# A change to a kernel

A Trainium2 kernel in Tile. Each change is traced through the code before it is run; then its result is given, and at the end why.

## The reference

~~~python
import numpy as np
import jax
import jax.numpy as jnp
def _softmax(x, axis=-1):
    return jax.nn.softmax(x, axis=axis)
def _gelu(x):
    return jax.nn.gelu(x, approximate=True)
def _silu(x):
    return jax.nn.silu(x)
def _sigmoid(x):
    return jax.nn.sigmoid(x)
def _layernorm(x, axis=-1, eps=1e-05):
    m = jnp.mean(x, axis=axis, keepdims=True)
    v = jnp.var(x, axis=axis, keepdims=True)
    return (x - m) / jnp.sqrt(v + eps)
def _scatter_add(tgt, idx, src, axis=0):
    return tgt.at[idx].add(src)
def _segment_sum(src, seg, n):
    return jax.ops.segment_sum(src, seg, n)
kernel_name = 'mk_gnn_resnorm_d1_gnn_r8_304728'
def setup_inputs(seed: int=0):
    np.random.seed(seed)
    _w = jnp.asarray
    def _rec_inputs():
        import jax
        import jax.numpy as jnp
        _gk = jax.random.key(seed)
        x = -0.000202 + 1 * jax.random.normal(jax.random.fold_in(_gk, 1), (12500, 64), jnp.float32)
        src = jax.random.randint(jax.random.fold_in(_gk, 2), (400000,), 0, 12500, jnp.int32)
        dst = jax.random.randint(jax.random.fold_in(_gk, 3), (400000,), 0, 12500, jnp.int32)
        _o = jnp.argsort(dst, stable=True)
        src = src[_o]
        dst = dst[_o]
        edge_attr_16 = 0.000196303 + 1.00016 * jax.random.normal(jax.random.fold_in(_gk, 11), (400000, 16), jnp.float32)
        return (x, src, dst, edge_attr_16)
    x, src, dst, edge_attr_16 = _rec_inputs()
    def _L0_gnn_setup():
        import jax, jax.numpy as jnp
        import numpy as np
        N_NODES = 12500
        N_EDGES = 200000
        HIDDEN = 64
        EDGE_DIM = 16
        key = jax.random.key(seed)
        ks = jax.random.split(key, 9)
        x = jax.random.normal(ks[0], (N_NODES, HIDDEN), dtype=jnp.float32)
        edge_index = jax.random.randint(ks[1], (2, N_EDGES), 0, N_NODES, dtype=jnp.int32)
        edge_attr = jax.random.normal(ks[2], (N_EDGES, EDGE_DIM), dtype=jnp.float32)
        s1 = 1.0 / np.sqrt(HIDDEN * 2 + EDGE_DIM)
        s2 = 1.0 / np.sqrt(HIDDEN)
        s3 = 1.0 / np.sqrt(HIDDEN * 2)
        W1 = jax.random.uniform(ks[3], (HIDDEN * 2 + EDGE_DIM, HIDDEN), jnp.float32, -s1, s1)
        b1 = jax.random.uniform(ks[4], (HIDDEN,), jnp.float32, -s1, s1)
        W2 = jax.random.uniform(ks[5], (HIDDEN, HIDDEN), jnp.float32, -s2, s2)
        b2 = jax.random.uniform(ks[6], (HIDDEN,), jnp.float32, -s2, s2)
        W3 = jax.random.uniform(ks[7], (HIDDEN * 2, HIDDEN), jnp.float32, -s3, s3)
        b3 = jax.random.uniform(ks[8], (HIDDEN,), jnp.float32, -s3, s3)
        return {'x': x, 'edge_index': edge_index, 'edge_attr': edge_attr, 'W1': W1, 'b1': b1, 'W2': W2, 'b2': b2, 'W3': W3, 'b3': b3}
    _L0_gnn_all = _L0_gnn_setup()
    _L0_gnn_in = {k: v for k, v in _L0_gnn_all.items() if k in ('W1', 'b1', 'W2', 'b2', 'W3', 'b3')}
    del _L0_gnn_all
    return {'x': x, 'src': src, 'dst': dst, 'edge_attr_16': edge_attr_16, 'L0_gnn_W1': _L0_gnn_in['W1'], 'L0_gnn_b1': _L0_gnn_in['b1'], 'L0_gnn_W2': _L0_gnn_in['W2'], 'L0_gnn_b2': _L0_gnn_in['b2'], 'L0_gnn_W3': _L0_gnn_in['W3'], 'L0_gnn_b3': _L0_gnn_in['b3']}
def reference(x, src, dst, edge_attr_16, L0_gnn_W1, L0_gnn_b1, L0_gnn_W2, L0_gnn_b2, L0_gnn_W3, L0_gnn_b3):
    import jax
    import jax.numpy as jnp
    def _L0_gnn_ref(x, edge_index, edge_attr, W1, b1, W2, b2, W3, b3):
        import jax, jax.numpy as jnp
        import numpy as np
        N_NODES = 12500
        N_EDGES = 200000
        HIDDEN = 64
        EDGE_DIM = 16
        src, dst = (edge_index[0], edge_index[1])
        m_in = jnp.concatenate([x[src], x[dst], edge_attr], axis=-1)
        h = jax.nn.silu(m_in @ W1 + b1)
        messages = jax.nn.silu(h @ W2 + b2)
        agg = jax.ops.segment_sum(messages, dst, num_segments=x.shape[0])
        node_in = jnp.concatenate([x, agg], axis=-1)
        return jax.nn.silu(node_in @ W3 + b3)
    edge_index = jnp.stack([src, dst])
    x = _layernorm(x + _L0_gnn_ref(x, edge_index, edge_attr_16, L0_gnn_W1, L0_gnn_b1, L0_gnn_W2, L0_gnn_b2, L0_gnn_W3, L0_gnn_b3), axis=-1)
    return x
_drawn_inputs = setup_inputs
def setup_inputs(seed=0):
    import zlib
    import numpy as np
    out = dict(_drawn_inputs(seed))
    spreads = {}
    factors = {}
    for name, (base, spread) in spreads.items():
        noise = np.random.default_rng([zlib.crc32(name.encode()), seed]).standard_normal(out[name].shape)
        drawn = base * np.exp(spread * noise) if base else spread * noise
        out[name] = jnp.asarray(drawn.astype(out[name].dtype))
    for name, factor in factors.items():
        out[name] = (out[name] * factor).astype(out[name].dtype)
    return out
~~~

## The kernel

This version passes the check below. Parts that the changes do not touch are left out, as marked.

~~~python
from contextlib import ExitStack
import concourse.bass as bass
import concourse.tile as tile
from concourse import mybir
from concourse.bass import ds
from concourse.masks import make_identity
from concourse._compat import with_exitstack
F32 = mybir.dt.float32
BF16 = mybir.dt.bfloat16
I32 = mybir.dt.int32
U8 = mybir.dt.uint8
AF = mybir.ActivationFunctionType
OP = mybir.AluOpType
AX = mybir.AxisListType
PSUM = bass.MemoryType.PSUM
DRAM = bass.MemoryType.DRAM
ENG = mybir.EngineType
P = 128
G = 4
CT = 24
OT = 8
S = 48
SCT = 240
AHEAD = 3
SECOND = 2
THIRD = 4
LAST = 6
RAW = 12
# ... lines 29 to 40 stand in the diff
@with_exitstack
def kernel_body(
    ctx: ExitStack,
    tc: tile.TileContext,
    x: bass.AP,
    xt: bass.AP,
# ... lines 47 to 52 stand in the diff
    attr_2: bass.AP,
    base: bass.AP,
    w1: bass.AP,
    b1: bass.AP,
    w2: bass.AP,
    b2: bass.AP,
    w3: bass.AP,
    b3: bass.AP,
    out: bass.AP,
    edges: int,
):
    nc = tc.nc
    N, D = x.shape
    const = ctx.enter_context(tc.tile_pool(name="const", bufs=1))
    dram = ctx.enter_context(tc.tile_pool(name="dram", bufs=1, space=DRAM))
    pa = dram.tile([N, D], F32, name="pa")
    badi = const.tile([1, 1], I32, name="badi")
    ident = const.tile([P, P], F32, name="ident")
    make_identity(nc, ident)
# ... lines 72 to 89 stand in the diff
    fast = ctx.enter_context(tc.tile_pool(name="fast", bufs=1))
    scp = ctx.enter_context(tc.tile_pool(name="scp", bufs=3))
    srcs = {}
    def sources(k, part=None):
        n = min(SCT, TILES - k * SCT)
        if k not in srcs:
            srcs[k] = scp.tile([P, SCT], I32, name="sc")
        p = part or slice(0, n)
        nc.sync.dma_start(srcs[k][:, p], src_c[:, k * SCT + p.start:k * SCT + p.stop])
    sources(0, slice(0, CT))
    bi = fast.tile([1, NO], I32, name="bi")
# ... lines 101 to 108 stand in the diff
    w1d = const.tile([P, P], F32, name="w1d")
    nc.vector.memset(w1d, 0.0)
    w2d = const.tile([P, P], F32, name="w2d")
    nc.vector.memset(w2d, 0.0)
    w3s = const.tile([P, D], F32, name="w3s")
    for s in range(2):
        h = slice(s * D, (s + 1) * D)
# ... lines 116 to 121 stand in the diff
    resident(0)
    for s in range(2):
        h = slice(s * D, (s + 1) * D)
        nc.scalar.dma_start(w2d[h, h], w2)
    resident(XC)
# ... lines 127 to 129 left out
    for s in range(3):
        part = const.tile([1, 2, D], BF16, name=f"part{s}")
        nc.vector.tensor_copy(part, left)
        if s < 2:
            nc.vector.tensor_tensor(left, left, part, op=OP.subtract)
        nc.scalar.dma_start(b2p[s:s + 1], part)
    b2r = const.tile([3, OT, D], BF16, name="b2r")
# ... lines 137 to 144 left out
    mis = ctx.enter_context(tc.tile_pool(name="mis", bufs=2, space=PSUM))
    def table(c):
        n = min(8 * P, N - c)
        ps = mis.tile([P, 8, D], F32, name="mm")
        k = (n + P - 1) // P
        for i in range(k):
            o = c + i * P
            nc.tensor.matmul(ps[:, i, :], xs[0:D, o:o + P], w1ab[:, 0, :], start=True, stop=True)
        j = c // (8 * P) % RB
        t = v[:, 2 * j:2 * j + 2].rearrange("p a i d -> p (a i) d")
        nc.scalar.copy(t[:, :k], ps[:, :k])
        f = n // P
        if f:
# ... lines 158 to 164 stand in the diff
    nc.gpsimd.iota(rowi, pattern=[[1, S]], base=0, channel_multiplier=0)
    coli = fast.tile([P, 1], I32, name="coli")
    nc.gpsimd.iota(coli, pattern=[[0, 1]], base=0, channel_multiplier=1)
    half = fast.tile([P, 2], I32, name="half")
    nc.vector.tensor_scalar(half[:, 0:1], coli, 1, None, op0=OP.arith_shift_right)
    nc.vector.tensor_scalar(half[:, 1:2], coli, 1, None, op0=OP.bitwise_and)
    colf = fast.tile([P, 2], F32, name="colf")
    nc.vector.tensor_copy(colf, half)
    mask = fast.tile([P, P], F32, name="mask")
    nc.vector.memset(mask[:, :D], 0.0)
    nc.vector.memset(mask[:, D:], 1.0)
    nc.vector.tensor_scalar(mask, mask, colf[:, 1:2], None, op0=OP.is_equal)
    wb = fast.tile([P, NO], F32, name="wb")
    wps = ctx.enter_context(tc.tile_pool(name="wps", bufs=1, space=PSUM))
    wrow = wps.tile([P, 512], F32, name="wrow")
    row = wrow[:, :S]
    nc.vector.tensor_copy(row, rowi)
    pb = mis.tile([P, NO], F32, name="mm")
    nc.tensor.matmul(pb, ones, bf, start=True, stop=True)
# ... lines 184 to 198 stand in the diff
    xrs = []
    for k in range(3):
        t = fast.tile([D + 1, 2 * S], F32, name=f"xr{k}")
        nc.vector.memset(t[D:], 1.0)
        xrs.append(t)
    xw = []
    for k in range(3):
        t = fast.tile([P, P], F32, name=f"xw{k}")
        nc.vector.memset(t, 0.0)
        for q in range(2):
            nc.sync.dma_start(t[E + q * A:E + (q + 1) * A, q * D:(q + 1) * D], w1[2 * D:2 * D + A, :])
        xw.append(t)
    octs = []
    for c in range(-(-TILES // CT)):
        t1 = min(TILES, (c + 1) * CT)
        octs += [(c, t, min(OT, t1 - t), t == c * CT, t + OT >= t1) for t in range(c * CT, t1, OT)]
    with tc.tile_pool(name="gat", bufs=AHEAD + 2) as gat, \
            tc.tile_pool(name="hot", bufs=2) as hot, \
            tc.tile_pool(name="ehp", bufs=THIRD + 3) as ehp, \
            tc.tile_pool(name="work", bufs=SECOND + 1) as work, \
            tc.tile_pool(name="msg", bufs=THIRD - SECOND + 1) as msg, \
            tc.tile_pool(name="ps1", bufs=2, space=PSUM) as ps1, \
# ... lines 221 to 266 stand in the diff
            o = RAW + -(-2 * P * (len(rpairs) + 1) // ROWS) + 1
            if o >= len(octs) - 1:
                break
            rpairs.append(o)
        single, rindex, rowreg = {}, {}, []
        pab = pa[:, :].bitcast(U8).rearrange("n d -> (n d)")
        def rows(o):
            lo = (o - RAW) * ROWS
            j, e0 = lo // (2 * P), lo % (2 * P)
            if o < RAW or j >= len(rpairs):
                return
            if e0 == 0:
                single[rpairs[j]] = rx.tile([P, 2, D], F32, name="rx")
            t = single[rpairs[j]].bitcast(U8)
            if o % 2 == 0:
                _, rowreg[:] = nc.values_load_multi_w_load_instructions(
                    rindex[j][0:1, e0:e0 + 2 * ROWS], engines=(ENG.SP,), min_val=0, max_val=4 * D * (N - 1),
                    skip_runtime_bounds_check_because="src names a node")
            for e in range(e0, e0 + ROWS):
                r = rowreg.pop(0)
                nc.sync.dma_start(t[e % P:e % P + 1, e // P, :], pab[ds(r, 4 * D)].rearrange("(o n) -> o n", o=1))
        def rbegun(o):
            j = (o - RAW) * ROWS // (2 * P)
            return o >= RAW and (o - RAW) * ROWS % (2 * P) == 0 and j < len(rpairs), j
        def rload(o):
# ... lines 292 to 315 stand in the diff
        def gather(o):
            c, t0, n, first, last = octs[o]
            ga = gat.tile([P, OT, D], F32, name="ga")
            sc = srcs[t0 // SCT][:, t0 % SCT:]
# ... lines 320 to 326 stand in the diff
                    in_offset=bass.IndirectOffsetOnAxis(ap=sc[:, i:i + 1], axis=0))
# ... lines 328 to 336 stand in the diff
        def window_load(o):
            if o % 4 == 0:
                bases(ENG.SP, o)
            xr = xrs[o % 3]
            nc.sync.dma_start(xr[:D, :].bitcast(U8), xt2b[:, ds(winreg.pop((ENG.SP, o)), 8 * S)])
            winrow[o] = xr
        def window_product(o):
            pw = mis.tile([P, P], F32, name="mm")
# ... lines 345 to 347 left out
        def window_copy(o):
            nc.vector.tensor_tensor(xw[o % 3][:E, :], winrow.pop(o)[:E, :], mask[:E, :], op=OP.mult)
        def load(c, o0=0, o1=CT // OT):
            if c not in loaded:
                loaded[c] = hot.tile([P, CT // 2 * P], F32, name="oh")
            e = slice(o0 * OT // 2 * P, o1 * OT // 2 * P)
            d = slice(c * CT // 2 * P + e.start, c * CT // 2 * P + e.stop)
            nc.sync.dma_start(loaded[c][E:, e], attr_2[:, d])
        hots = {}
# ... lines 357 to 362 stand in the diff
                                        rel[:, at:at + k * w].rearrange("p (i s) -> p i s", s=w)[:, :, None, :].to_broadcast([P, k, S, w]),
                                        op=OP.is_equal)
            k = n // 2
            compare(0, k, 0, 2)
# ... lines 367 to 370 left out
        def turn(o):
            n = octs[o][2]
            eh = hots[o][0].bitcast(BF16).rearrange("p i s (t w) -> p i (s t) w", w=2)
            ph = psh.tile([P, OT // 2, P], F32, name="ph")
            k = (n + 1) // 2
            for i in range(k):
                nc.tensor.matmul(ph[:E, i, :], eh[:, i, :, 1], identb,
                                 start=(i == 0), stop=(i == k - 1), skip_group_check=True)
            hots[o].append(ph)
        def turned(o):
            c, t0, n, first, last = octs[o]
            eh, ph = hots[o]
            e = o % 3 * OT // 2 * P
# ... lines 384 to 387 left out
        def first_layer(o):
            c, t0, n, first, last = octs[o]
            n2 = n + n % 2
            k = n2 // 2
            ga = got.pop(o)
# ... lines 393 to 402 stand in the diff
                xg = msg.tile([P, OT // 2, P], F32, name="m")
# ... lines 404 to 416 stand in the diff
            nc.scalar.activation(h[:, :k], p1[:, :k], AF.Silu)
            made[o] = h, eh
        def second_layer(o):
            c, t0, n, first, last = octs[o]
            n2 = n + n % 2
            k = n2 // 2
            h, eh = made.pop(o)
            p2 = ps2.tile([P, OT, D], F32, name="p2")
            nc.tensor.matmul(p2[:, :n2, :], one3, b2r[:, :n2, :], start=True, stop=False, skip_group_check=True)
            for i in range(k):
                nc.tensor.matmul(p2[:, 2 * i:2 * i + 2, :].rearrange("p s d -> p (s d)"), h[:, i, :], w2d,
                                 start=False, stop=(i == k - 1), skip_group_check=True)
            columns(o + 1, ENG.Activation, 1)
            m = msg.tile([P, OT, D], F32, name="m")
            nc.scalar.activation(m[:, :n2], p2[:, :n2], AF.Silu)
            made[o] = m, eh
        def add_up(o):
            c, t0, n, first, last = octs[o]
            m, eh = made.pop(o)
            pg = sums[:, o % 4, :]
            for i in range(n):
# ... lines 438 to 454 stand in the diff
            xa = nx.tile([P, G, D], F32, name="xa")
            nc.sync.dma_start(xa[:n // G], x[c:c + n, :].rearrange("(p i) d -> p i d", i=G))
            nodes.setdefault(q, {})["xa"] = xa
        acc = wrow[:, 256:256 + G * D].rearrange("p (i d) -> p i d", i=G)
        def node_begin(q, acc):
            p = groups[q][1] // G
            assert p * G == groups[q][1]
            nodes.setdefault(q, {})["acc"] = acc
            nc.tensor.matmul(acc[:p], one3[:, :p], b3r, start=True, stop=False, skip_group_check=True)
        def node_x(q, i):
            c, n = groups[q]
            xv = xs[0:D, c:c + n].rearrange("k (p i) -> k i p", i=G)
# ... lines 467 to 473 stand in the diff
            p = groups[q][1] // G
            z = nx.tile([P, G, D], F32, name="z")
            nc.scalar.activation(z[:p], nodes[q]["acc"][:p], AF.Silu)
            nodes[q]["z"] = z
        def node_add(q):
            p = groups[q][1] // G
            of = nodes.pop(q)
            nc.vector.tensor_add(v[:p, q % (2 * RB)], of["xa"][:p], of["z"][:p])
        def node_stats(q, i):
            p = groups[q][1] // G
# ... lines 484 to 490 left out
        def divide(q, i):
            p = groups[q][1] // G
            vi = v[:p, q % (2 * RB), i, :]
            j = q * G + i
            nc.vector.tensor_scalar(vi, vi, mv[:p, j, 0:1], rstd[:p, j:j + 1], op0=OP.subtract, op1=OP.mult)
# ... lines 496 to 502 stand in the diff
        todo = {}
        def later(o, f, *a):
            todo.setdefault(min(o, NO), []).append((f, a))
        early = sum(d < NCH for d in due)
        batches = [(q, min(q + RB, early - 1)) for q in range(0, early - 1, RB)]
        rest = early - 1
        for q in range(rest):
            o = lead[due[q]] + LAST - 1
            later(o - G, node_begin, q, acc)
            for i in range(G):
                later(o - G + i, node_x, q, i)
                later(o + i, node_sums, q, i)
# ... lines 515 to 520 stand in the diff
            dense = q1 == rest
            later(o, root, q0, q1)
            later(o + 1, inverse, q0, q1)
            for r in range(q1 - q0):
                for i in range(G):
                    later(o + 1 + (r if dense else G * r + i), divide, q0 + r, i)
                later(o + 1 + (r if dense else G * r + G), store, q0 + r)
        def limits():
            evi = xs.bitcast(I32)[:, :3 * NCH]
# ... lines 530 to 546 stand in the diff
            nc.vector.tensor_copy(badi, bs)
        def times(lags):
            at = {}
            for o in range(NO):
                at.setdefault(o + lags.get(NO - 1 - o, lags[None]), []).append(o)
            return at
# ... lines 553 to 558 left out
        window_product(0)
        window_copy(0)
        load(0, 0, 1)
# ... lines 562 to 571 stand in the diff
            compare_nodes(0)
            compare_nodes(1)
            turn(0)
            turned(0)
# ... lines 576 to 595 stand in the diff
                index(o + 3)
# ... lines 597 to 602 stand in the diff
                    load(octs[o + 3][0])
                if o + 3 < NO:
                    window_load(o + 3)
# ... lines 606 to 608 left out
                    window_product(o + 1)
                if o % 4 == 0 and 4 <= o < NO + 4:
                    bases(ENG.DVE, o - 4)
# ... lines 612 to 618 stand in the diff
                if o < NO:
                    first_layer(o)
                for f, a in todo.get(o, []) if o < NO else []:
                    if f is node_silu:
                        f(*a)
                if o == 0:
                    nc.vector.tensor_copy(b2r, b2p[:, 0:1, :].to_broadcast([3, OT, D]))
                if o + 1 < NO:
# ... lines 627 to 629 left out
                        window_product(o + 2)
                        window_copy(o + 2)
                    columns(o, ENG.DVE, 1)
# ... lines 633 to 645 stand in the diff
                for q in adds.get(o, []):
                    add_up(q)
                for q in seconds.get(o, []):
# ... lines 649 to 662 left out
                if o in (NO - 3, NO - 2):
                    for q in (rest,) if o == NO - 3 else range(rest + 1, NG):
                        node_begin(q, acc if q == rest else mis.tile([P, G, D], F32, name="mm"))
# ... lines 666 to 670 left out
            bad = limits()
            assert NO not in todo
# ... lines 673 to 680 left out
            verdict(bad)
# ... lines 682 to 688 left out
def general(ctx, tc, ident, x, xt, src_c, dst_c, dst_row, attr_t, w1, b1, w2, b2, w3, b3, out, edges):
    nc = tc.nc
    N, D = x.shape
    A = attr_t.shape[0]
    turns = edges // (U * P)
    assert turns * U * P == edges
    ROWS = N + P
    dram = ctx.enter_context(tc.tile_pool(name="gdram", bufs=1, space=DRAM))
    const = ctx.enter_context(tc.tile_pool(name="gconst", bufs=1))
    pa = dram.tile([N, D], F32, name="gpa")
    pb = dram.tile([N, D], F32, name="gpb")
    accs = [dram.tile([ROWS, D], F32, name=f"acc{k}") for k in range(NACC)]
    w1ab = const.tile([D, 2, D], F32, name="gw1ab")
    nc.sync.dma_start(w1ab, w1[0:2 * D, :].rearrange("(s k) m -> k s m", k=D))
    w1c = const.tile([A, D], F32, name="w1c")
    nc.sync.dma_start(w1c, w1[2 * D:2 * D + A, :])
    b1c = const.tile([D, 1], F32, name="b1c")
    nc.sync.dma_start(b1c, b1.rearrange("(k o) -> k o", o=1))
    w2b = const.tile([D + 1, D], F32, name="w2b")
    nc.sync.dma_start(w2b[0:D, :], w2)
    nc.sync.dma_start(w2b[D:D + 1, :], b2.rearrange("(o k) -> o k", o=1))
    w3x = const.tile([D, D], F32, name="gw3x")
    nc.sync.dma_start(w3x, w3[0:D, :])
    w3b = const.tile([D + 1, D], F32, name="w3b")
    nc.sync.dma_start(w3b[0:D, :], w3[D:2 * D, :])
    nc.sync.dma_start(w3b[D:D + 1, :], b3.rearrange("(o k) -> o k", o=1))
    before = const.tile([P, P], F32, name="before")
    col = const.tile([P, P], I32, name="col")
    nc.gpsimd.iota(col, pattern=[[1, P]], base=0, channel_multiplier=-1)
    nc.vector.tensor_scalar(before, col, 0.0, None, op0=OP.is_lt)
    spare = const.tile([P, 1], F32, name="spare")
    sparei = const.tile([P, 1], I32, name="sparei")
# ... lines 721 to 730 left out
    with tc.tile_pool(name="gpre", bufs=3) as pre, tc.tile_pool(name="zero", bufs=1) as zp, \
            tc.tile_pool(name="gpre_ps", bufs=4, space=PSUM) as pps:
# ... lines 733 to 750 left out
    groups = [(t, min(G, U - t)) for t in range(0, U, G)]
    with tc.tile_pool(name="turn", bufs=1) as turn, tc.tile_pool(name="ggat", bufs=GAHEAD + 2) as gat, \
            tc.tile_pool(name="gwork", bufs=2) as work, tc.tile_pool(name="sums", bufs=3) as sums, \
            tc.tile_pool(name="gps1", bufs=2, space=PSUM) as ps1, \
            tc.tile_pool(name="gps2", bufs=2, space=PSUM) as ps2, \
            tc.tile_pool(name="gps3", bufs=2, space=PSUM) as ps3:
        with tc.For_i(0, turns, 1) as it:
# ... lines 758 to 766 left out
            def gather(g):
                t0, n = groups[g]
                ga = gat.tile([P, G, D], F32, name="gga")
# ... lines 770 to 775 left out
                at = gat.tile([A, G * P], F32, name="at")
# ... lines 777 to 781 left out
            def compute(g):
                t0, n = groups[g]
                ga, gb, at, dr = got.pop(g)
# ... lines 785 to 798 left out
                p1 = ps1.tile([D, G * P], F32, name="gp1")
                nc.tensor.matmul(p1[:, :w], w1c, at[:, :w], start=True, stop=False, skip_group_check=True)
                for i in range(n):
                    c = slice(i * P, (i + 1) * P)
                    nc.tensor.matmul(p1[:, c], ga[:, i, :], ident, start=False, stop=False, skip_group_check=True)
                    nc.tensor.matmul(p1[:, c], gb[:, i, :], ident, start=False, stop=(i == n - 1),
                                     skip_group_check=True)
# ... lines 806 to 818 left out
            def scatter(g):
                t0, n = groups[g]
                s, ix = done.pop(g)
                for i in range(n):
                    nc.gpsimd.indirect_dma_start(
                        out=accs[(t0 + i) % NACC][:, :],
                        out_offset=bass.IndirectOffsetOnAxis(ap=ix[:, i:i + 1], axis=0),
                        in_=s[:, i, :], in_offset=None, compute_op=OP.add)
            for g in range(min(GAHEAD, len(groups))):
                gather(g)
            for g in range(len(groups)):
                if g + GAHEAD < len(groups):
# ... lines 831 to 834 left out
            scatter(len(groups) - 1)
    with tc.tile_pool(name="ld", bufs=3) as ld, tc.tile_pool(name="nw", bufs=3) as nw, \
            tc.tile_pool(name="np1", bufs=3, space=PSUM) as np1, \
            tc.tile_pool(name="np2", bufs=3, space=PSUM) as np2:
# ... lines 839 to 842 left out
        for k, (c, n) in enumerate(node_groups):
            xc = ld.tile([D, G * P], F32, name="gxn")
            nc.sync.dma_start(xc[:, :n], xt[:, c:c + n])
# ... lines 846 to 848 left out
            for i, p in tiles(c, n):
                r = slice(c + i * P, c + i * P + p)
                parts = []
                for q in range(NACC):
                    a = ld.tile([P, D], F32, name=f"a{q}")
                    nc.sync.dma_start(a[:p], accs[q][r, :])
                    parts.append(a)
                for q in range(1, NACC):
                    nc.vector.tensor_add(parts[0][:p], parts[0][:p], parts[q][:p])
                e = slice(i * P, i * P + p)
                nc.tensor.transpose(pt[:, e], parts[0][:p, :], ident[:p, :p])
                nc.scalar.copy(h[0:D, e], pt[:, e])
# ... lines 861 to 874 left out
        for k, (c, n) in enumerate(node_groups):
            for i, p in tiles(c, n):
                j = k * G + i
                nc.vector.tensor_scalar(v[:p, k, i, :], v[:p, k, i, :], mv[:p, j, 0:1], rstd[:p, j:j + 1],
                                        op0=OP.subtract, op1=OP.mult)
                nc.sync.dma_start(out[c + i * P:c + i * P + p, :], v[:p, k, i, :])
def kernel(x, src, dst, edge_attr_16, L0_gnn_W1, L0_gnn_b1, L0_gnn_W2, L0_gnn_b2, L0_gnn_W3, L0_gnn_b3):
    import numpy as np
    import concourse.bacc as bacc
    from concourse.bass_utils import run_bass_kernel_spmd
    x = np.ascontiguousarray(x)
# ... lines 886 to 888 left out
    assert tiles * P == e
    pad = (tiles % 2) * P
    dst = np.asarray(dst)
    chunks = -(-tiles // CT)
    more = chunks * CT * P - e
    attr_2 = np.concatenate([np.asarray(edge_attr_16), np.zeros((more, a), x.dtype)])
    attr_2 = attr_2.reshape(-1, 2, P, a).transpose(1, 3, 0, 2).reshape(2 * a, -1)
    arrays = {
        "x": x,
        "xt": np.concatenate([x, np.zeros((P, d), x.dtype)]).T,
# ... lines 899 to 904 stand in the diff
        "attr_2": attr_2,
        "base": dst[::OT * P][None],
# ... lines 907 to 913 stand in the diff
        kernel_body(tc, *args, e)
    r = run_bass_kernel_spmd(nc, [arrays], core_ids=[0])
    return r.results[0]["out_0"]
~~~

## The check

Each version is built for the chip and then run in the instruction-level simulator with its race detector on. The run must end, and the outputs must be finite and agree with the reference within bounds. A version can fail by a data race, a semaphore race, a deadlock, NaN or inf, wrong values, a read of memory that it has not written, or a refusal by the build. The simulator fills memory that was never written with NaN and refuses most reads of bytes that still belong to an earlier tile. Tile gives a tile its slot at its first write; tiles of one tag take their slots in the order in which the code first writes them, while other ready work may be reordered; a deadlock over slots is found when the kernel is built.

## Change 1, to the kernel above

~~~diff
--- before.py
+++ after.py
@@ -29,12 +29,18 @@
 BEGIN = 6
 TABLES = 7
 ACOLS = (40, 32)
-VCOLS = (32, 0, 32, 4)
+VCOLS = (32, 0, 32, 24)
 ROWS = 16
 LOADS = (16, 32)
-XADDR = 37344
+XADDR = 16640
+X2ADDR = XADDR + 50528
+AADDR = X2ADDR + 50016
+HALF = 6144
+OVER = 304
+TURN = 195
 QUIET = 6
 LAG = CT * P // 32
+AHEADS = 256
 U = 125
 NACC = 4
 GAHEAD = 2
@@ -47,6 +53,7 @@
     xt2: bass.AP,
     src_c: bass.AP,
     src_row: bass.AP,
+    src_pair: bass.AP,
     dst_c: bass.AP,
     dst_row: bass.AP,
     attr_t: bass.AP,
@@ -72,18 +79,19 @@
     identb = const.tile([P, P], BF16, name="identb")
     nc.vector.tensor_copy(identb, ident)
     with ExitStack() as inner:
-        windows(inner, tc, ident, identb, badi, pa, x, xt, xt2, src_c, src_row, dst_c, dst_row, attr_t, attr_2, base, w1, b1, w2, b2, w3, b3, out, edges)
-    flag = nc.values_load(badi[0:1, 0:1], min_val=0, max_val=2 * P,
+        windows(inner, tc, ident, identb, badi, pa, x, xt, xt2, src_c, src_row, src_pair, dst_c, dst_row, attr_t, attr_2, base, w1, b1, w2, b2, w3, b3, out, edges)
+    flag = nc.values_load(badi[0:1, 0:1], min_val=0, max_val=4 * P,
                           skip_runtime_bounds_check_because="a count of partitions")
     with tc.If(flag > 0):
         general(tc, ident, x, xt, src_c, dst_c, dst_row, attr_t, w1, b1, w2, b2, w3, b3, out, edges)
-def windows(ctx, tc, ident, identb, badi, pa, x, xt, xt2, src_c, src_row, dst_c, dst_row, attr_t, attr_2, base, w1, b1, w2, b2, w3, b3, out, edges):
+def windows(ctx, tc, ident, identb, badi, pa, x, xt, xt2, src_c, src_row, src_pair, dst_c, dst_row, attr_t, attr_2, base, w1, b1, w2, b2, w3, b3, out, edges):
     nc = tc.nc
     N, D = x.shape
     NP = xt.shape[1]
     A = attr_t.shape[0]
     TILES = edges // P
     NO = base.shape[1]
+    STEP = CT * P * N // edges
     assert 2 * (S + A) == P and N + S <= NP
     E = 2 * S
     const = ctx.enter_context(tc.tile_pool(name="fconst", bufs=1))
@@ -101,8 +109,15 @@
     nc.sync.dma_start(bi, base)
     w1ab = const.tile([D, 2, D], F32, name="w1ab")
     nc.sync.dma_start(w1ab, w1[0:2 * D, :].rearrange("(s k) m -> k s m", k=D))
-    dc = fast.tile([P, TILES], I32, name="dc")
-    nc.sync.dma_start(dc[:, :CT], dst_c[:, :CT])
+    dcp = ctx.enter_context(tc.tile_pool(name="dcp", bufs=2))
+    dcs = {}
+    def dests(k, part=None):
+        n = min(SCT, TILES - k * SCT)
+        if k not in dcs:
+            dcs[k] = dcp.tile([P, SCT], I32, name="dc")
+        p = part or slice(0, n)
+        nc.sync.dma_start(dcs[k][:, p], dst_c[:, k * SCT + p.start:k * SCT + p.stop])
+    dests(0, slice(0, CT))
     left = const.tile([1, 2, D], F32, name="left")
     nc.scalar.dma_start(left[:, 0, :], b2.rearrange("(o k) -> o k", o=1))
     nc.scalar.dma_start(left[:, 1, :], b3.rearrange("(o k) -> o k", o=1))
@@ -116,6 +131,10 @@
         nc.scalar.dma_start(w1d[h, h], w1[0:D, :])
     XC = 2048
     xs = fast.tile([P, NP], F32, name="xs")
+    x2 = fast.tile([P, N], F32, name="x2")
+    def resident2(c):
+        w = min(XC, N - c)
+        nc.scalar.dma_start(x2[D:, c:c + w], xt[:, c:c + w])
     def resident(c):
         w = min(XC, NP - c)
         nc.scalar.dma_start(xs[:D, c:c + w], xt[:, c:c + w])
@@ -158,7 +177,8 @@
             nc.scalar.dma_start(pa[c:c + f * P, :].rearrange("(i p) d -> p i d", p=P), t[:, :f])
         if n % P:
             nc.scalar.dma_start(pa[c + f * P:c + n, :], t[:n % P, f, :])
-    agg = fast.tile([P, NP], F32, name="agg")
+    NA = max(HALF + OVER, N - HALF + S)
+    agg = fast.tile([P, NA], F32, name="agg")
     bf = fast.tile([1, NO], F32, name="bf")
     nc.vector.tensor_copy(bf, bi)
     rowi = fast.tile([P, S], I32, name="rowi")
@@ -184,15 +204,25 @@
     nc.vector.tensor_copy(wb, pb)
     bi8 = bf.bitcast(I32)
     nc.vector.tensor_scalar(bi8, bi, 8.0, None, op0=OP.mult)
-    rel = dc.bitcast(F32)
-    def relative(a, b):
+    assert N - 1 - HALF <= NA - S and TURN // (CT // OT) * STEP >= HALF + LAG
+    assert (TURN - 1) // (CT // OT) * STEP + AHEADS <= HALF + OVER - S
+    nc.vector.tensor_scalar(bi[:, :TURN], bi[:, :TURN], float(HALF + OVER - S), None, op0=OP.min)
+    nc.vector.tensor_scalar(bi[:, TURN:], bi[:, TURN:], float(-HALF), 0.0, op0=OP.add, op1=OP.max)
+    nc.vector.tensor_scalar(bi, bi, 4.0, float(AADDR), op0=OP.mult, op1=OP.add)
+    def relative(k, a, b):
+        dc = dcs[k]
+        rel = dc.bitcast(F32)
+        z = k * SCT // OT
         f = b // OT * OT
         if f > a:
             nc.vector.tensor_tensor(rel[:, a:f].rearrange("p (c t) -> p c t", t=OT),
                                     dc[:, a:f].rearrange("p (c t) -> p c t", t=OT),
-                                    wb[:, a // OT:f // OT, None].to_broadcast([P, (f - a) // OT, OT]), op=OP.subtract)
+                                    wb[:, z + a // OT:z + f // OT, None].to_broadcast([P, (f - a) // OT, OT]), op=OP.subtract)
         if f < b:
             nc.vector.tensor_scalar(rel[:, f:b], dc[:, f:b], wb[:, NO - 1:NO], None, op0=OP.subtract)
+    def limit(k, i):
+        n = min(SCT, TILES - k * SCT)
+        nc.vector.tensor_reduce(lims[:, i, k:k + 1], dcs[k].bitcast(F32)[:, :n], AX.X, (OP.min, OP.max)[i])
     w1bb = fast.tile([D + 1, 2, D], F32, name="w1bb")
     nc.vector.tensor_copy(w1bb[:D], w1ab[:, 1:2, :].to_broadcast([D, 2, D]))
     nc.sync.dma_start(w1bb[D:, :, :], b1.rearrange("(o s k) -> o s k", o=1, s=1).to_broadcast([1, 2, D]))
@@ -221,46 +251,53 @@
             tc.tile_pool(name="ps2", bufs=1, space=PSUM) as ps2, \
             tc.tile_pool(name="psh", bufs=1, space=PSUM) as psh, \
             tc.tile_pool(name="psa", bufs=1, space=PSUM) as psa, \
-            tc.tile_pool(name="cx", bufs=5) as cx, tc.tile_pool(name="cxi", bufs=3) as cxi, \
+            tc.tile_pool(name="cx", bufs=6) as cx, tc.tile_pool(name="cxi", bufs=6) as cxi, \
             tc.tile_pool(name="rx", bufs=2) as rx, tc.tile_pool(name="rxi", bufs=2) as rxi, \
             tc.tile_pool(name="nx", bufs=2) as nx, tc.tile_pool(name="nv", bufs=1) as nv:
         got, loaded, made = {}, {}, {}
-        RATE = sum(ACOLS) + sum(VCOLS)
-        pairs = []
-        while True:
-            o = BEGIN + -(-2 * P * (len(pairs) + 1) // RATE) + 2
-            if o >= len(octs) - QUIET:
-                break
-            pairs.append(o)
+        xb, x2b = xs.bitcast(U8), x2.bitcast(U8)
+        start = fast.tile([1, 8], F32, name="start")
+        nc.vector.memset(start[:, 0:4], float(XADDR))
+        nc.vector.memset(start[:, 4:8], float(X2ADDR))
+        counts = {ENG.Activation: ACOLS, ENG.DVE: VCOLS}
+        assert all(k % 8 == 0 for k in VCOLS + LOADS)
+        pairs = {}
+        for eng, parts_ in counts.items():
+            pairs[eng] = []
+            while True:
+                o = BEGIN + -(-2 * P * (len(pairs[eng]) + 1) // sum(parts_)) + 2
+                if o >= len(octs) - QUIET:
+                    break
+                pairs[eng].append(o)
+        slots = {o: [eng for eng in counts if o in pairs[eng]] for o in range(len(octs))}
         cols, indices = {}, {}
-        xb = xs.bitcast(U8)
         def columns(o, eng, part):
             if o < BEGIN:
                 return
-            lo = (o - BEGIN) * RATE
-            if eng == ENG.Activation:
-                lo, n = lo + sum(ACOLS[:part]), ACOLS[part]
-            else:
-                lo, n = lo + sum(ACOLS) + sum(VCOLS[:part]), VCOLS[part]
-            hi, most = lo + n, LOADS[eng == ENG.DVE]
+            lo = (o - BEGIN) * sum(counts[eng]) + sum(counts[eng][:part])
+            hi, most = lo + counts[eng][part], LOADS[eng == ENG.DVE]
             while lo < hi:
                 j, e0 = lo // (2 * P), lo % (2 * P)
-                if j >= len(pairs):
+                if j >= len(pairs[eng]):
                     return
                 n = min(hi - lo, 2 * P - e0, most)
-                if pairs[j] not in cols:
-                    cols[pairs[j]] = cx.tile([P, P], F32, name="cx")
-                t = cols[pairs[j]].bitcast(U8)
+                key = eng, pairs[eng][j]
+                if key not in cols:
+                    cols[key] = cx.tile([P, P], F32, name="cx")
+                t = cols[key].bitcast(U8)
                 _, regs = nc.values_load_multi_w_load_instructions(
-                    indices[j][0:1, e0:e0 + n], engines=(eng,), min_val=XADDR,
-                    max_val=XADDR + 4 * (N - 1), skip_runtime_bounds_check_because="src names a node")
-                for e, r in zip(range(e0, e0 + n), regs):
-                    h = slice(e // P * D, (e // P + 1) * D)
-                    to, frm = t[h, e % P * 4:e % P * 4 + 4], xb[:D, ds(r - XADDR, 4)]
-                    if eng == ENG.DVE:
-                        nc.vector.tensor_reduce(to, frm[:, :, None], AX.X, OP.max)
-                    else:
-                        nc.scalar.copy(to, frm)
+                    indices[eng, j][0:1, e0:e0 + n], engines=(eng,), min_val=XADDR,
+                    max_val=X2ADDR + 4 * (N - 1), skip_runtime_bounds_check_because="src names a node")
+                def at(i, u, a):
+                    return u[:, ds(regs[i].with_bounds(min_val=a, max_val=a + 4 * (N - 1)) - a, 4)]
+                for i in range(n):
+                    e = e0 + i
+                    if eng == ENG.Activation:
+                        h, k = slice(e // P * D, (e // P + 1) * D), e % P
+                        nc.scalar.copy(t[h, 4 * k:4 * k + 4], at(i, xb, XADDR)[:D])
+                    elif e % 8 < 4:
+                        k = e // 8 * 4 + e % 4
+                        nc.vector.tensor_tensor(t[:, 4 * k:4 * k + 4], at(i, xb, XADDR), at(i + 4, x2b, X2ADDR), op=OP.max)
                 lo += n
         rpairs = []
         while True:
@@ -292,24 +329,32 @@
             yes, j = rbegun(o)
             if yes:
                 rindex[j] = rxi.tile([1, 2 * P], I32, name="rxi")
-                e = (octs[rpairs[j]][1] + 2) * P
+                e = (octs[rpairs[j]][1] + 2 * len(slots[rpairs[j]])) * P
                 nc.sync.dma_start(rindex[j], src_row[:, e:e + 2 * P])
         def raddress(o):
             yes, j = rbegun(o)
             if yes:
                 nc.vector.tensor_scalar(rindex[j], rindex[j], 4.0 * D, None, op0=OP.mult)
         def begun(o):
-            first, behind = -(-(o - BEGIN) * RATE // (2 * P)), -(-(o + 1 - BEGIN) * RATE // (2 * P))
-            return range(max(0, first), max(0, min(behind, len(pairs))))
+            for eng in counts:
+                rate = sum(counts[eng])
+                first, behind = -(-(o - BEGIN) * rate // (2 * P)), -(-(o + 1 - BEGIN) * rate // (2 * P))
+                for j in range(max(0, first), max(0, min(behind, len(pairs[eng])))):
+                    yield eng, j
         def index(o):
-            for j in begun(o):
+            for eng, j in begun(o):
                 t = cxi.tile([1, 2 * P], I32, name="cxi")
-                e = octs[pairs[j]][1] * P
-                nc.sync.dma_start(t, src_row[:, e:e + 2 * P])
-                indices[j] = t
+                e = octs[pairs[eng][j]][1] + 2 * slots[pairs[eng][j]].index(eng)
+                nc.sync.dma_start(t, (src_pair if eng == ENG.DVE else src_row)[:, e * P:(e + 2) * P])
+                indices[eng, j] = t
         def address(o):
-            for j in begun(o):
-                nc.vector.tensor_scalar(indices[j], indices[j], 4.0, float(XADDR), op0=OP.mult, op1=OP.add)
+            for eng, j in begun(o):
+                t = indices[eng, j]
+                if eng == ENG.DVE:
+                    t = t.rearrange("o (b e) -> o b e", e=8)
+                    nc.vector.scalar_tensor_tensor(t, t, 4.0, start[:, None, :].to_broadcast([1, P // 4, 8]), op0=OP.mult, op1=OP.add)
+                else:
+                    nc.vector.tensor_scalar(t, t, 4.0, float(XADDR), op0=OP.mult, op1=OP.add)
         winrow, winreg = {}, {}
         xt2b = xt2.bitcast(U8)
         sums = psa.tile([P, 4, S], F32, name="pg")
@@ -320,7 +365,7 @@
             if n % 2:
                 nc.vector.memset(ga[:, n, :], 0.0)
             for i in range(n):
-                if o in (pairs, rpairs)[i // 2 % 2] and i < 4:
+                if i // 2 < len(slots[o]) + (o in rpairs):
                     continue
                 nc.gpsimd.indirect_dma_start(
                     out=ga[:, i, :], out_offset=None, in_=x if o < RAW else pa[:, :],
@@ -328,9 +373,9 @@
             got[o] = ga
         def bases(eng, o):
             n = min(4, NO - o)
-            at, unit = (bi8, 8) if eng == ENG.SP else (bi, 1)
+            at, least, most = (bi8, 0, 8 * (N - 1)) if eng == ENG.SP else (bi, AADDR, AADDR + 4 * (NA - S))
             _, regs = nc.values_load_multi_w_load_instructions(
-                at[0:1, o:o + n], engines=(eng,), min_val=0, max_val=unit * (N - 1),
+                at[0:1, o:o + n], engines=(eng,), min_val=least, max_val=most,
                 skip_runtime_bounds_check_because="dst names a node")
             for i in range(n):
                 winreg[eng, o + i] = regs[i]
@@ -357,6 +402,8 @@
         def compare_nodes(o):
             c, t0, n, first, last = octs[o]
             eh = ehp.tile([P, OT // 2, S, 2], F32, name="eh")
+            rel = dcs[t0 // SCT].bitcast(F32)
+            t0 = t0 % SCT
             def compare(i, k, s, w):
                 at = t0 + 2 * i + s
                 nc.vector.tensor_tensor(eh[:, i:i + k, :, s:s + w], row[:, None, :, None].to_broadcast([P, k, S, w]),
@@ -393,10 +440,10 @@
             oh, eh = hots.pop(o)
             p1 = ps1.tile([P, OT // 2, P], F32, name="p1")
             if o < RAW:
-                c = 1 if o in pairs else 0
+                c = len(slots[o])
                 nc.tensor.matmul(p1[:, :k], xw[o % 3], oh, start=True, stop=False, skip_group_check=True)
-                if c:
-                    nc.tensor.matmul(p1[:, 0, :], w1d, cols.pop(o), start=False, stop=False, skip_group_check=True)
+                for i, eng in enumerate(slots[o]):
+                    nc.tensor.matmul(p1[:, i, :], w1d, cols.pop((eng, o)), start=False, stop=False, skip_group_check=True)
                 pt = mis.tile([P, OT // 2, P], F32, name="mm")
                 for i in range(c, k):
                     nc.tensor.transpose(pt[:, i, :], ga[:, 2 * i:2 * i + 2, :].rearrange("p s d -> p (s d)"), ident)
@@ -404,13 +451,13 @@
                 nc.vector.tensor_copy(xg[:, c:k], pt[:, c:k])
                 nc.tensor.matmul(p1[:, c:k], w1d, xg[:, c:k], start=False, stop=True, skip_group_check=True)
             else:
-                c = 1 if o in pairs else 0
+                c = len(slots[o])
                 for i in range(c, k):
-                    g2 = single.pop(o) if o in rpairs and i == 1 else ga[:, 2 * i:2 * i + 2, :]
+                    g2 = single.pop(o) if o in rpairs and i == c else ga[:, 2 * i:2 * i + 2, :]
                     nc.tensor.matmul(p1[:, i, :], g2.rearrange("p s d -> p (s d)"), ident,
                                      is_transpose=True, start=(i == c), stop=False, skip_group_check=True)
-                if c:
-                    nc.tensor.matmul(p1[:, 0, :], w1d, cols.pop(o), start=False, stop=False, skip_group_check=True)
+                for i, eng in enumerate(slots[o]):
+                    nc.tensor.matmul(p1[:, i, :], w1d, cols.pop((eng, o)), start=False, stop=False, skip_group_check=True)
                 nc.tensor.matmul(p1[:, :k], xw[o % 3], oh, start=False, stop=True, skip_group_check=True)
             columns(o, ENG.Activation, 0)
             h = work.tile([P, OT // 2, P], F32, name="h")
@@ -438,17 +485,23 @@
                 s = i % 2
                 nc.tensor.matmul(pg[s * D:(s + 1) * D, :], m[:, i, :], eh[:, i // 2, :, s],
                                  start=(i < 2), stop=(i >= n - 2), skip_group_check=True)
+        def clear(a, b):
+            nc.vector.memset(agg[:, a:b], 0.0)
         def add_window(o):
-            a = agg[:, ds(winreg.pop((ENG.DVE, o)), S)]
+            if o == TURN:
+                nc.vector.tensor_copy(agg[:, :OVER], agg[:, HALF:HALF + OVER])
+                clear(HALF, NA)
+            a = agg.bitcast(U8)[:, ds((winreg.pop((ENG.DVE, o)) - AADDR).with_bounds(min_val=0, max_val=4 * (NA - S), guaranteed_mod_val=0, out_of_modulus=4), 4 * S)].bitcast(F32)
             nc.vector.tensor_tensor(a, a, sums[:, o % 4, :], op=OP.add)
         groups = [(c, min(G * P, N - c)) for c in range(0, N, G * P)]
+        assert HALF % (G * P) == 0 and N <= 2 * HALF + G * P
         NG = len(groups)
         RB = 5
         v = nv.tile([P, 2 * RB, G, D], F32, name="v")
         mv = nv.tile([P, NG * G, 2], F32, name="mv")
         rstd = nv.tile([P, NG * G], F32, name="rstd")
         eps = nv.tile([P, 1], F32, name="eps")
-        LP = 10
+        LP = -(-TILES // SCT)
         nodes = {}
         def node_load(q):
             c, n = groups[q]
@@ -467,7 +520,8 @@
             nc.tensor.matmul(nodes[q]["acc"][:n // G, i, :], xv[:, i], w3x, start=False, stop=False, skip_group_check=True)
         def node_sums(q, i):
             c, n = groups[q]
-            av = agg[:, c:c + n].rearrange("k (p i) -> k i p", i=G)
+            a = c if c < HALF else c - HALF
+            av = agg[:, a:a + n].rearrange("k (p i) -> k i p", i=G)
             nc.tensor.matmul(nodes[q]["acc"][:n // G, i, :], av[:, i], w3s, start=False, stop=(i == G - 1),
                              skip_group_check=True)
         def node_silu(q):
@@ -496,7 +550,6 @@
         def store(q):
             c, n = groups[q]
             nc.sync.dma_start(out[c:c + n, :].rearrange("(p i) d -> p i d", i=G), v[:n // G, q % (2 * RB)])
-        STEP = CT * P * N // edges
         due = [-(-(c + n + LAG) // STEP) for c, n in groups]
         NCH = octs[-1][0] + 1
         lead = {c: o for o, (c, t, n, first, last) in enumerate(octs) if first}
@@ -515,6 +568,8 @@
                 later(o + G + 1 + i, node_stats, q, i)
             later(o - 1, node_load, q)
             later(o + G, node_silu, q)
+            if groups[q][0] < HALF:
+                later(o + 2 * G, clear, max(groups[q][0], OVER), groups[q][0] + G * P)
             todo[o + G + 1].insert(0, (node_add, (q,)))
         for q0, q1 in batches:
             o = lead[due[q1 - 1]] + LAST + 2 * G
@@ -530,17 +585,19 @@
             nc.gpsimd.iota(evi, pattern=[[STEP, NCH], [0, 3]], base=0, channel_multiplier=0)
             lag = xs[:, 3 * NCH:3 * NCH + NO]
             nc.vector.tensor_tensor(lag, evi[:, :NO], wb, op=OP.subtract)
-            lim = nv.tile([P, 3], F32, name="lim")
+            lim = nv.tile([P, 4], F32, name="lim")
             nc.vector.tensor_reduce(lim[:, 0:1], lims[:, 0, :], AX.X, OP.min)
             nc.vector.tensor_reduce(lim[:, 1:2], lims[:, 1, :], AX.X, OP.max)
             nc.vector.tensor_reduce(lim[:, 2:3], lag, AX.X, OP.max)
-            bad = nv.tile([P, 3], F32, name="bad")
+            nc.vector.tensor_reduce(lim[:, 3:4], lag, AX.X, OP.min)
+            bad = nv.tile([P, 4], F32, name="bad")
+            nc.vector.tensor_scalar(bad[:, 3:4], lim[:, 3:4], float(-AHEADS), None, op0=OP.is_lt)
             nc.vector.tensor_scalar(bad[:, 0:1], lim[:, 0:1], 0.0, None, op0=OP.is_lt)
             nc.vector.tensor_scalar(bad[:, 1:2], lim[:, 1:2], float(S - 1), None, op0=OP.is_gt)
             nc.vector.tensor_scalar(bad[:, 2:3], lim[:, 2:3], float(LAG), None, op0=OP.is_gt)
             return bad
         def verdict(bad):
-            pc = mis.tile([1, 3], F32, name="mm")
+            pc = mis.tile([1, 4], F32, name="mm")
             nc.tensor.matmul(pc, onec, bad, start=True, stop=True)
             bs = nv.tile([1, 1], F32, name="bs")
             nc.vector.tensor_reduce(bs, pc, AX.X, OP.add)
@@ -562,10 +619,9 @@
         load(0, 1, 3)
         window_load(1)
         window_load(2)
-        relative(0, CT)
+        relative(0, 0, CT)
         lims = nv.tile([P, 2, LP], F32, name="lims")
         tables = list(range(0, N, 8 * P))
-        cuts = [SCT] + [min(t + 46 * OT, TILES) for t in range(SCT, TILES, 46 * OT)]
         per = -(-len(tables) // TABLES)
         parts = list(range(0, NP, XC))
         with tc.manual_schedule(engines={ENG.PE, ENG.Activation, ENG.DVE, ENG.SP}):
@@ -576,20 +632,21 @@
             for o in range(NO + 2):
                 if o == 0:
                     sources(0, slice(CT, SCT))
-                    nc.sync.dma_start(dc[:, CT:SCT], dst_c[:, CT:SCT])
-                for k in parts[3 * o - 3:3 * o] if o else []:
-                    n = min(XC, NP - k)
+                    dests(0, slice(CT, SCT))
+                for k in range(0, NA, XC)[3 * o - 3:3 * o] if o else []:
+                    n = min(XC, NA - k)
                     nc.scalar.activation(agg[:, k:k + n], zero.to_broadcast([P, n]), AF.Copy)
                 if o < 2:
                     for c in parts[2:5] if o == 0 else parts[5:]:
                         resident(c)
+                if 2 <= o < 5:
+                    for c in parts[3 * o - 6:3 * o - 3]:
+                        resident2(c)
                 if o == 3:
                     for s in range(2):
                         nc.scalar.dma_start(w3s[s * D:(s + 1) * D, :], w3[D:2 * D, :])
                     nc.scalar.dma_start(w3x, w3[0:D, :])
                     nc.vector.tensor_copy(b3r, b2p[:, 1:2, :].to_broadcast([3, G, D]))
-                if o == 8:
-                    nc.scalar.dma_start(dc[:, SCT:], dst_c[:, SCT:])
                 if o == RAW:
                     nc.vector.memset(mv, 1.0)
                     nc.vector.memset(eps, 1e-5)
@@ -597,6 +654,10 @@
                 rload(o + 3)
                 if o % (SCT // OT) == 6 and (o // (SCT // OT) + 1) * SCT < TILES:
                     sources(o // (SCT // OT) + 1)
+                ahead = o // (SCT // OT) + 1
+                phase = o % (SCT // OT) if ahead * SCT < TILES else None
+                if phase == 14:
+                    dests(ahead)
                 if o + AHEAD < NO:
                     gather(o + AHEAD)
                 if o + 3 < NO and octs[o + 3][3]:
@@ -612,7 +673,12 @@
                 for q in folds.get(o, []):
                     add_window(q)
                 if o == 1:
-                    relative(CT, SCT)
+                    relative(0, CT, SCT)
+                for k in range(3 * o - 3, 3 * o) if 1 <= o < 6 else []:
+                    if k < 2 * len(parts):
+                        c = parts[k // 2]
+                        t, w = (x2[:D], N) if k % 2 else (xs[D:], NP)
+                        nc.vector.memset(t[:, c:min(c + XC, w)], 0.0)
                 if o + 2 < NO:
                     compare_nodes(o + 2)
                 columns(o, ENG.DVE, 0)
@@ -633,13 +699,13 @@
                     turned(o + 1)
                     columns(o, ENG.DVE, 2)
                 columns(o, ENG.DVE, 3)
-                if 10 <= o < 9 + len(cuts):
-                    relative(cuts[o - 10], cuts[o - 9])
-                if 30 <= o < 30 + 2 * LP and o % 2 == 0:
-                    k = (o - 30) // 2
-                    part = rel[:, k * TILES // LP:(k + 1) * TILES // LP]
-                    nc.vector.tensor_reduce(lims[:, 0, k:k + 1], part, AX.X, OP.min)
-                    nc.vector.tensor_reduce(lims[:, 1, k:k + 1], part, AX.X, OP.max)
+                if phase == 20:
+                    relative(ahead, 0, min(SCT, TILES - ahead * SCT))
+                for i in range(2):
+                    if phase == 22 + 2 * i:
+                        limit(ahead, i)
+                    if o == 10 + 2 * i:
+                        limit(0, i)
                 if o >= 1:
                     for c in tables[(o - 1) * per:o * per]:
                         table(c)
@@ -899,6 +965,7 @@
         "xt2": np.repeat(np.concatenate([x, np.zeros((P, d), x.dtype)]).T, 2, axis=1),
         "src_c": np.asarray(src).reshape(tiles, P).T,
         "src_row": np.asarray(src)[None],
+        "src_pair": np.concatenate([np.asarray(src), np.zeros(pad, np.asarray(src).dtype)]).reshape(-1, 2, P // 4, 4).transpose(0, 2, 1, 3).reshape(1, -1),
         "dst_c": dst.reshape(tiles, P).T,
         "dst_row": np.concatenate([dst, np.full(pad, -1, dst.dtype)])[None],
         "attr_t": np.concatenate([np.asarray(edge_attr_16), np.zeros((pad, a), x.dtype)]).T,
@@ -907,7 +974,7 @@
         "w1": L0_gnn_W1, "b1": L0_gnn_b1, "w2": L0_gnn_W2, "b2": L0_gnn_b2, "w3": L0_gnn_W3, "b3": L0_gnn_b3,
     }
     arrays = {f"in_{k}": np.ascontiguousarray(v) for k, v in arrays.items()}
-    nc = bacc.Bacc("TRN2", target_bir_lowering=False, num_devices=1)
+    nc = bacc.Bacc("TRN2", target_bir_lowering=False, num_devices=1, dynamic_dma_scratch_size=8192)
     args = [nc.dram_tensor(k, v.shape, mybir.dt.from_np(v.dtype), kind="ExternalInput").ap() for k, v in arrays.items()]
     args.append(nc.dram_tensor("out_0", (n, d), F32, kind="ExternalOutput").ap())
     with tile.TileContext(nc) as tc:
~~~

### Trace

1. Hunks in order.
- Constants: `VCOLS` sums to 88; `XADDR = 16640`, `X2ADDR`, `AADDR`, `HALF`, `OVER`, `TURN`, `AHEADS`.
- New input `src_pair`; flag bound `4 * P`; `STEP` moved up.
- `dc` becomes pool `dcp` (2 slots of [128, 240] I32), filled by `dests`.
- New `x2` [128, N], loaded by `resident2`.
- `agg` shrinks to `NA` columns.
- `bi` is clamped and turned into byte addresses; `relative` and `limit` work per chunk.
- `cx` and `cxi` get 6 slots; `pairs` per engine; the DVE copy becomes a U8 `tensor_tensor` max of `xs` and `x2`.
- `rload`, `index`, `gather`, `first_layer` follow `slots`; `begun`, `address`, `bases`, `compare_nodes` change too.
- `clear`, the `TURN` move in `add_window`, `LP`, folded `node_sums`.
- A fourth limit; main loop: `resident2`, zero memsets, phases 14, 20, 22, 24.
- Host: `src_pair`, DMA scratch 8192.

2. Sizes. TILES = 3125, NO = ceil(3125/8) = 391, NP = 12628 (50512 bytes), STEP = 3072·12500//400000 = 96, LAG = 96, NA = max(6448, 6404) = 6448, LP = 14. `parts = list(range(0, NP, XC))` = 0, 2048, 4096, 6144, 8192, 10240, 12288: seven entries.

3. Asserts. 12499 − 6144 = 6355 ≤ 6400. 195//3·96 = 6240 ≥ 6240. 194//3·96 + 256 = 6400 ≤ 6400. 6144 % 512 = 0 and 12500 ≤ 12800. `VCOLS + LOADS` are all multiples of 8. Every one holds, two with equality.

4. `resident2` trips: `for c in parts[3 * o - 6:3 * o - 3]`. o = 2 takes parts[0:3], o = 3 parts[3:6], o = 4 parts[6:9] = [12288]. Does the last part overrun `x2`, which has N and not NP columns? `w = min(XC, N - c)` = 212, so the slice is 12288:12500. All of `x2[D:]` is loaded by o = 4.

5. Zero memsets: k runs 0 to 14 over o = 1..5, and `k < 2 * len(parts)` keeps 0 to 13. Even k clears `xs[D:]`, odd k `x2[:D]`; k = 12 covers 12288:12628, k = 13 covers 12288:12500, both at o = 5. `columns` returns below BEGIN = 6, so both halves are written before the first max. The `agg` zeroing covers range(0, 6448, 2048) = four pieces, at o = 1 and 2.

6. The max. Partitions 0–63 see x bytes against 0, partitions 64–127 see 0 against x bytes; unsigned bytes below 2^24 pass exactly through the fp32 ALU. Both inputs start at partition 0, so the quadrant hazard on the Trainium skill's page "VectorE: DVE Perf Modes" does not arise. `src_pair` lays out each 8 entries as 4 edges of the even tile and then the same 4 of the odd tile. e = 0 gives k = 0 with regs 0 and 4; e = 11 gives k = 7; e = 251 gives k = 127. Rate 88 and parts 32, 32, 24 keep `e0` and `n` multiples of 8, so `i + 4 < n`. `start` holds XADDR four times, then X2ADDR, matching. Host size: 400128 entries = 1563 blocks of 256, and `e` is even because t0 is a multiple of 8.

7. Addresses. The registers hold absolute addresses and the code subtracts the base again (`- a`, `- AADDR`). If the expression is computed, any constant gives the right offset; the constants serve to let it fold away. The spacings agree with the sizes rounded to 32: 50512→50528, 50000→50016. The base fell by 37344 − 16640 = 20704; scratch gives 8192 and `dc` 12512, total 20704. That matches exactly, with `dcp` placed after `fast`.

8. Space. Old: `xs` 50528, `agg` 50528, `dc` 12512 = 113568. New: 50528 + 50016 + 25792 + 1920 (`dcp`) = 128256. `cx` adds 512; `cxi` adds 3·1024. Growth 14688 + 3584 = 18272, less 8192 of scratch, is about 10 KiB net. The total cannot be formed, since several tiles stand in lines left out. The printed large tiles (`hot` 12288, `gat` 10240, `ehp` 10752, `work` and `msg` 6144 each, `v` 10240, `rx` and indices about 12000) bring the sum to about 200 KB against 221184 available; no overflow is shown.

9. Halved scratch. The Trainium skill's page "Debugging Trainium Hangs" ties the carveout to descriptor counts on the Pool queue. Each gather names 128 rows; the build's limit for 8192 is something the Trainium skill does not say, so this stays a residual risk.

10. `dcp` rotation. Chunk k+1 is loaded at o = 30k + 14 into the slot of chunk k−1, whose last reader `compare_nodes(30k − 1)` ran at o = 30k − 3. `relative` comes at phase 20, the limits at 22 and 24, first use at phase 28. Last chunk 13 has 3125 − 3120 = 5 tiles: f = 0, so only the `wb[:, NO - 1:NO]` branch runs, for oct 390. `lims` columns 0 to 13 are all written. The rest of `compare_nodes` is left out; `c, t0, n` are taken before `t0 % SCT`.

11. `cx` and `cxi` slots. ACT pairs: o = 8 + ceil(256(j+1)/72) = 12, 16, 19; fills start at o = 6, 10, 13. DVE pairs: 8 + ceil(256(j+1)/88) = 11, 14, 17; fills start at 6, 8, 11, 14. A tile lives about 6 trips at a period of 3.6 (ACT) or 2.9 (DVE): at most 2–3 each, within 6. Index tiles live from o − 3 to the end of the fill, about 7 trips: at most 3 per engine, so 6 is just enough. With both engines and an rpair on one oct, c = 2, `single` serves i = 2, and `gather` skips i//2 < 3, consistent with `rload`'s offset.

12. PSUM `p1`. `start=(i == c)` clears the bank's bits; the `w1d` matmuls into columns below c overwrite, and the `xw` matmul then adds, as the Trainium skill's page "PSUM — Partial Sum Buffer" describes. c ≤ 2 < k = 4; the last oct (k = 3) has no pairs because of QUIET.

13. `bi` rewrite. `bf` and `bi8` read `bi` before the in-place ops. Addresses stay below 2^24. Oct 195 has a base near 195·32 = 6240, so 96 after the shift; oct 194 near 6208, below the clamp of 6400.

14. The turn. `agg[:, :OVER]` takes nodes 6144 to 6447. Group 0 read those columns near o = 26–29. Columns 304 to 6143 must be cleared before reuse. Group q: due = ceil((512(q+1)+96)/96), o = 3·due + 5, clear at o + 8. Group 0 clears 304:512 at 34. Group 11: due 65, o = 200, sums at 200–203, clear at 208; its columns 5632+ are reused by node 11776, near oct 368. Group 1: clear at 49, reuse near oct 206. Every reuse follows its clear by over 100 trips.

15. Does group 11 miss late adds? Its nodes end at 6143, and octs from 195 on start near 6240, three windows beyond. Group 12 (c = 6144) reads column 0 onward at due 71, o = 218, after the turn near 195 + lag. Group 24 reads 6144:6356, zeroed by `clear(HALF, NA)` and refilled. Group 11's read is disjoint from both the copy and that clear. The dynamic slice makes Tile order the adds against all readers of `agg`.

16. Fallback. `lag` min against −256: the nominal range is 0 to −64 with noise of a few nodes to tens, so the flag stays 0. `limits` overwrites `xs` columns only after the last `columns`.

17. Weighing. No printed line produces a certain fault. Possible ones, by order met: a build refusal (space, register-offset U8 `tensor_tensor`, up to 32 registers at once as before, small scratch), then a slot deadlock in `cxi`. The riskiest new access is the full-partition max over `xs[D:]` and `x2[:D]`, closed by the memset loop that ends at o = 5. The forecast is a pass.

Verdict before the run: it passes the check (chance of passing: 62 in 100).

### Result

The version passed the check. It also gave the right result on a Trainium2 chip.

## Why change 1 passed

A near version gave wrong values:

~~~text
output 0 (12500, 64): relative error 7.309e-02 (under 2e-2 is asked for); farthest at (12490, 51): 3.0186147689819336 for 0.07849900424480438
~~~

From that version to this one:

~~~diff
--- before.py
+++ after.py
@@ -30,5 +30,5 @@
 TABLES = 7
 ACOLS = (40, 32)
-VCOLS = (32, 0, 32, 16)
+VCOLS = (32, 0, 32, 24)
 ROWS = 16
 LOADS = (16, 32)
@@ -521,5 +521,5 @@
         def node_sums(q, i):
             c, n = groups[q]
-            a = c % HALF
+            a = c if c < HALF else c - HALF
             av = agg[:, a:a + n].rearrange("k (p i) -> k i p", i=G)
             nc.tensor.matmul(nodes[q]["acc"][:n // G, i, :], av[:, i], w3s, start=False, stop=(i == G - 1),
~~~

The easiest place to break is the folded read of `agg` in `node_sums`. From oct `TURN` on, `bi[:, TURN:]` has `HALF` subtracted once, so node n ≥ 6144 is summed in column n − 6144, up to 12499 − 6144 = 6355. The reader has to subtract `HALF` once too. This rule comes from the code, and `a = c if c < HALF else c - HALF` keeps it.

N = 12500 exceeds 2·6144 = 12288, so the last group (q = 24, c = 12288, 212 nodes) must read columns 6144:6356. `clear(HALF, NA)` zeroes those columns at the turn, and `add_window` refills them.

The near version had `a = c % HALF`. For groups 0 to 23 this gives the same value, but for c = 12288 it gives 0. Nodes 12288 to 12499 then took the sums of nodes 6144 to 6355 from columns 0:212. No per-group `clear` touches those columns, because it starts at `max(groups[q][0], OVER)`. The values were finite but wrong, and the message's farthest element, (12490, 51), lies in that group. The same wrong read would occur on a chip (not run). The other line that differs, 16 against 24 in `VCOLS`, changes the rate of the DVE column fills (80 against 88, both multiples of 8) and so which source rows come that way; it does not touch the column that `node_sums` reads. The passing kernel before the change read `agg[:, c:c + n]` unfolded, so it had no such place.

The trace in hindsight. Step 15 decided it: group 24 reads 6144:6356.

Steps recounted and found true:
- Step 11, "fills start at 6, 8, 11, 14": the fourth DVE fill starts at 6 + 768//88 = 14, so this holds.
- Step 14, "Every reuse follows its clear by over 100 trips" holds for groups 1 to 11. For group 0, columns 304:512 are cleared at 34 and reused after 195, which also holds.

One count is off. Step 15 puts 6240 "three windows beyond" the end of group 11; the gap of 96 nodes is two windows of `S` = 48, or three octs of about 32 nodes each. Its conclusion stands, and no other false step was found.

The run settles the doubts over space, the 8192 scratch, the U8 `tensor_tensor` and the `cxi` slots. Step 7 guessed how the address expression folds, step 8 estimated a total, and steps 10, 14 and 15 rested on left-out lines (`compare_nodes`, `folds`).

To carry over. When an accumulator is folded to reuse columns, evaluate the reader's index against the writer's shift for the last group as well, since N may exceed twice the fold. A modulo and a single subtraction differ there.
